# Buckets graph edges into block pairs, then applies four graph layers

A Trainium2 kernel in Tile, and a series of changes to it. Each change is traced through the code, then its result is given.

`bucket_edges` turns each of the 100096 padded edges into a block pair `key` (25 × 25) and a slot within it. It works in 46 chunks of 17 × 128 edges, with one-hot compares on the vector engine and running counts by matmul in PSUM. Each edge becomes a 16-byte record (packed local rows, two weights, a score) that an indirect DMA from GpSimd scatters into the DRAM `table`, which was first filled with padding records. `dense_layers` loads the table, splits field 0 into `keys` and `keyd`, builds 128 × 128 adjacency blocks from one-hot matrices and applies them by matmul through the layers. Tile orders all tile accesses; the scatters are declared independent of each other, and manual dependencies put the padding fill before them and the table load after them. `flag` records whether any slot reached 256.

## The inputs

The reference program's inputs, by name, type and shape:

~~~text
x: float32 [3125, 256]
src: int32 [100000]
dst: int32 [100000]
edge_attr_128: float32 [100000, 128]
edge_weight: float32 [100000]
edge_weight_n2: float32 [100000]
L0_gnn_W1: float32 [256, 256]
L0_gnn_W2: float32 [256, 256]
L1_gnn_Wn: float32 [256, 256]
L1_gnn_bn: float32 [256]
L1_gnn_We: float32 [256, 128]
L1_gnn_be: float32 [256]
L1_gnn_attn: float32 [1, 1, 256]
L2_gnn_gamma: float32 [256]
L2_gnn_beta: float32 [256]
L2_gnn_W_in: float32 [256, 256]
L2_gnn_b_in: float32 [256]
L2_gnn_W_out: float32 [256, 256]
L2_gnn_b_out: float32 [256]
L2_gnn_W_x2i: float32 [512, 512]
L2_gnn_b_x2i: float32 [512]
L2_gnn_W_h2h: float32 [256, 512]
L3_gnn_W_conv: float32 [256, 128]
L3_gnn_b_conv: float32 [128]
L3_gnn_W_lin: float32 [128, 64]
L3_gnn_b_lin: float32 [64]
L3_gnn_W_dec1: float32 [64, 128]
L3_gnn_b_dec1: float32 [128]
L3_gnn_W_dec2: float32 [128, 256]
L3_gnn_b_dec2: float32 [256]
~~~

## The kernel

This version passes the check below. Parts that the changes do not touch are left out, as marked.

~~~python
from contextlib import ExitStack
import concourse.bass as bass
import concourse.tile as tile
from concourse import mybir
from concourse.bass import ds
from concourse._compat import with_exitstack
F32 = mybir.dt.float32
BF = mybir.dt.bfloat16
I32 = mybir.dt.int32
AF = mybir.ActivationFunctionType
OP = mybir.AluOpType
AX = mybir.AxisListType
DVE = mybir.EngineType.DVE
PSUM = bass.MemoryType.PSUM
DATA = mybir.DependencyInfo(mybir.DependencyClass.Sync, mybir.DependencyReason.DATA)
P = 128
PE_ = 125
G = 4
GE = G * P
BIG = 1.0e30
EPS = 1e-5
def row_bcast(vec, parts=P):
    return bass.AP(tensor=vec.tensor, offset=vec.offset, ap=[[0, parts], [1, vec.shape[0]]])
def column(vec):
    return vec.rearrange("(n o) -> n o", o=1)
F16 = mybir.dt.float16
ET = mybir.EngineType
NBK = 25
KB = 26
TB = 2
CH = 17
EC = 782
NCHK = EC // CH
NT = NBK * NBK * TB
TS = NBK * TB
VR = 125
@with_exitstack
def tile_gnn(ctx: ExitStack, tc: tile.TileContext, a: dict, out: bass.AP):
    nc = tc.nc
    top = ctx.enter_context(tc.tile_pool(name="top", bufs=1))
    dram = ctx.enter_context(tc.tile_pool(name="fdram", bufs=1, space=bass.MemoryType.DRAM))
    kept = dict(
        table=dram.tile([P * NT, 4], F32, name="table"),
        xw=dram.tile([P, NBK, 256], F32, name="xw"),
        rows=dram.tile([2, NT, P], BF, name="rows"),
        dinv=top.tile([P, NBK], F32, name="f_dinv"),
        kc=top.tile([P, 1], F32, name="f_kc"),
        flag=top.tile([1, 1], I32, name="f_flag"),
# ... lines 49 to 54 left out
    with cmp.Else():
        b = dict(a)
        E = 100000
# ... lines 58 to 61 left out
def pair(ap, cols):
    p, n = ap.ap[0], ap.ap[1]
    return bass.AP(tensor=ap.tensor, offset=ap.offset, ap=[list(p), list(n), [0, cols // 2], [1, 2]])
def repeat(ap, n):
    p, c = ap.ap[0], ap.ap[1]
    return bass.AP(tensor=ap.tensor, offset=ap.offset, ap=[list(p), [0, n], [2, c[1] // 2], [1, 2]])
def in_pairs(ap):
    return ap.rearrange("p n (c two) -> p n c two", two=2)
@with_exitstack
def bucket_edges(ctx: ExitStack, tc: tile.TileContext, a: dict, kept: dict):
    nc = tc.nc
    one = ctx.enter_context(tc.tile_pool(name="b_one", bufs=1))
    fdram = ctx.enter_context(tc.tile_pool(name="b_dram", bufs=1, space=bass.MemoryType.DRAM))
    ps1 = ctx.enter_context(tc.tile_pool(name="b_ps1", bufs=1, space=PSUM))
    ps2 = ctx.enter_context(tc.tile_pool(name="b_ps2", bufs=2, space=PSUM))
    table = kept["table"]
    iota = one.tile([P, P], F32, name="iota")
    nc.gpsimd.iota(iota, pattern=[[1, P]], base=0, channel_multiplier=0, allow_small_or_imprecise_dtypes=True)
    iota_p = one.tile([P, 1], F32, name="iota_p")
    nc.gpsimd.iota(iota_p, pattern=[[0, 1]], base=0, channel_multiplier=1, allow_small_or_imprecise_dtypes=True)
    iota_b = one.tile([P, P], BF, name="iota_b")
    nc.vector.tensor_copy(iota_b, iota)
    ident = one.tile([P, P], F32, name="ident")
    nc.vector.tensor_scalar(ident, iota, iota_p, None, op0=OP.is_equal)
    ident_b = one.tile([P, P], BF, name="ident_b")
    nc.vector.tensor_copy(ident_b, ident)
    upper = one.tile([P, P], BF, name="upper")
    nc.vector.tensor_scalar(upper, iota, iota_p, None, op0=OP.is_gt)
    ones_b = one.tile([P, 1], BF, name="ones_b")
    nc.vector.memset(ones_b, 1.0)
    first = ExitStack()
    tmp = first.enter_context(tc.tile_pool(name="b_tmp", bufs=1))
    pad = tmp.tile([P, NT, 4], F32, name="pad")
    nc.vector.memset(pad[:, :, 1:3], 0.0)
    nc.vector.memset(pad[:, :, 0], 65535.0)
    nc.vector.memset(pad[:, :, 3], -BIG)
    empty = nc.sync.dma_start(table.rearrange("(p t) w -> p (t w)", p=P), pad.rearrange("p t w -> p (t w)"))
    def divided(v, name):
        n = tmp.tile([P, EC], I32, name="n")
        nc.sync.dma_start(n, v.rearrange("(p c) -> p c", p=P))
        m = tmp.tile([P, EC], I32, name="m")
        nc.vector.tensor_scalar(m, n, 5243.0, None, op0=OP.mult)
        row = tmp.tile([P, EC], I32, name=f"row_{name}")
        nc.vector.tensor_scalar(row, m, 17, None, op0=OP.arith_shift_right)
        odd = tmp.tile([P, EC], I32, name="m")
        nc.vector.tensor_scalar(odd, row, 1, None, op0=OP.bitwise_and)
        b = tmp.tile([P, EC], F32, name="b")
        nc.vector.scalar_tensor_tensor(b, row, -25.0, n, op0=OP.mult, op1=OP.add)
        u = tmp.tile([P, EC], F32, name="u")
        nc.vector.scalar_tensor_tensor(u, b, -12.0, odd, op0=OP.add, op1=OP.mult)
        blk = tmp.tile([P, EC], F32, name=f"blk_{name}")
        nc.vector.scalar_tensor_tensor(blk, u, -2.0, b, op0=OP.mult, op1=OP.add)
        return row, blk
    def doubled(dst, src):
        nc.vector.tensor_copy(dst, src[:, :, None].to_broadcast([P, EC, 2]))
    _, db_t = divided(a["dst_t"], "d")
    _, sb_t = divided(a["src_t"], "s")
    key_row = fdram.tile([P, EC], F16, name="key_row")
    db_row = fdram.tile([P, EC], BF, name="db_row")
    k16 = tmp.tile([P, EC], F16, name="k16")
    nc.vector.scalar_tensor_tensor(k16, db_t, float(NBK), sb_t, op0=OP.mult, op1=OP.add)
    nc.sync.dma_start(key_row, k16)
    d16 = tmp.tile([P, EC], BF, name="d16")
    nc.vector.tensor_copy(d16, db_t)
    nc.sync.dma_start(db_row, d16)
    row_d, db = divided(a["dst"], "d")
    row_s, sb = divided(a["src"], "s")
    kd = one.tile([P, EC, 2, 2], BF, name="kd")
    doubled(kd[:, :, 0, :], db)
    doubled(kd[:, :, 1, :], sb)
    kk = one.tile([P, EC, 2], F16, name="kk")
    key = one.tile([P, EC], F32, name="key")
    nc.vector.scalar_tensor_tensor(key, db, float(NBK), sb, op0=OP.mult, op1=OP.add)
    doubled(kk, key)
    kp = one.tile([P, EC, 2], BF, name="kp")
    doubled(kp, row_d)
    rec = one.tile([P, EC, 4], F32, name="rec")
    nc.vector.scalar_tensor_tensor(rec[:, :, 0], row_s, 256.0, row_d, op0=OP.mult, op1=OP.add)
    for i, n in ((1, "edge_weight"), (2, "edge_weight_n2")):
        w = tmp.tile([P, EC], F32, name="w")
# ... lines 142 to 144 left out
    slots = one.tile([P, EC], F32, name="slots")
    two = ctx.enter_context(tc.tile_pool(name="b_two", bufs=2))
    KD = 2
    attn = one.tile([P, KD], F32, name="attn")
    be = one.tile([P, KD], F32, name="be")
    for t, v in ((attn, a["L1_gnn_attn"].rearrange("o h c -> (o h c)")), (be, a["L1_gnn_be"])):
        nc.scalar.dma_start(t, v.rearrange("(k p) -> p k", p=P))
    we = one.tile([P, KD, P], F32, name="we")
    nc.scalar.dma_start(we, a["L1_gnn_We"].rearrange("(k p) f -> p k f", p=P))
    vps = ps1.tile([P, P + 1], F32, name="vps")
# ... lines 155 to 160 left out
    vb = one.tile([P, P], F32, name="vb")
    nc.scalar.activation(vb, vps[:, :P], AF.Copy)
    nc.scalar.activation(kept["kc"], vps[:, P:], AF.Copy)
    W1 = one.tile([P, KD, 256], F32, name="W1")
    nc.scalar.dma_start(W1, a["L0_gnn_W1"].rearrange("(k p) m -> p k m", p=P))
    def project(b):
        x = two.tile([P, 256], F32, name="x")
        nc.scalar.dma_start(x, a["x_rows"][:, b, :])
        tp = ps1.tile([P, KD, P], F32, name="tp")
        for k in range(KD):
            nc.tensor.transpose(tp[:, k, :], x[:, k * P:(k + 1) * P], ident)
        xT = two.tile([P, KD, P], F32, name="xT")
        nc.scalar.activation(xT, tp, AF.Copy)
        hp = ps1.tile([P, 256], F32, name="hp")
        for k in range(KD):
            nc.tensor.matmul(hp, xT[:, k, :], W1[:, k, :], start=(k == 0), stop=(k == KD - 1))
        h = two.tile([P, 256], F32, name="h")
        nc.scalar.activation(h, hp, AF.Copy)
        nc.sync.dma_start(kept["xw"][:, b, :], h)
    deg = ps1.tile([P, KB], F32, name="deg")
    base = one.tile([KB, KB], BF, name="base")
# ... lines 182 to 185 left out
    W = CH * P
    done = []
    for k in range(NCHK):
        c0 = k * CH
        cs = slice(c0, c0 + CH)
        kr = two.tile([P, CH, P], F16, name="kr")
        nc.sync.dma_start(kr.rearrange("p n c -> p (n c)"), row_bcast(krow[c0 * P:c0 * P + W]))
        dr = two.tile([KB, W], BF, name="dr")
        nc.sync.dma_start(dr, row_bcast(drow[c0 * P:c0 * P + W], KB))
        t = two.tile([P, CH, P], F32, name="ea", bufs=3)
        nc.sync.dma_start(t, ea[:, cs, :])
        oh = two.tile([P, CH, 2, KB], BF, name="oh")
        nc.vector.tensor_tensor(in_pairs(oh.rearrange("p n w c -> p (n w) c")),
                                repeat(iota_b[:, :KB], 2 * CH),
                                pair(kd[:, cs].rearrange("p n w two -> p (n w) two"), KB), op=OP.is_equal)
        cnt = ps2.tile([KB, CH + 1, KB], F32, name="cnt")
        nc.tensor.matmul(cnt, ident_b[:KB, :KB], base[:, None, :].to_broadcast([KB, CH + 1, KB]),
                         start=True, stop=False, skip_group_check=True)
        for c in range(CH):
            nc.tensor.matmul(cnt[:, c + 1:, :], oh[:, c, 0, :],
                             oh[:, c, 1:2, :].to_broadcast([P, CH - c, KB]),
                             start=False, stop=(c == CH - 1), skip_group_check=True)
        pre = two.tile([KB, CH + 1, KB], BF, name="pre")
        nc.scalar.activation(pre, cnt, AF.Copy)
        base = pre[:, CH, :]
        eq = two.tile([P, CH, P], BF, name="eq")
        nc.vector.tensor_tensor(in_pairs(eq), in_pairs(kr), pair(kk[:, cs, :], P), op=OP.is_equal)
        nc.vector.tensor_tensor(eq, eq, upper[:, None, :].to_broadcast([P, CH, P]), op=OP.mult)
        dT = two.tile([KB, W], BF, name="dT")
        nc.vector.tensor_scalar(dT, dr, iota_p[:KB], None, op0=OP.is_equal)
        place = ps2.tile([P, 512], F32, name="place")
# ... lines 217 to 223 left out
        sel = two.tile([P, CH, KB], F32, name="sel")
        nc.vector.tensor_tensor(sel, look, oh[:, :, 1, :], op=OP.mult)
        col = two.tile([P, CH], F32, name="col")
        nc.vector.tensor_reduce(col, sel, axis=AX.X, op=OP.add)
        nc.vector.tensor_tensor(slots[:, cs], col, rank, op=OP.add)
        ov = two.tile([P, CH], F32, name="ov")
        nc.vector.tensor_scalar(ov, slots[:, cs], float(TB * P), float(P * NT * P), op0=OP.is_ge, op1=OP.mult)
        s_i = two.tile([P, CH], I32, name="s_i")
        nc.vector.tensor_tensor(s_i, slots[:, cs], ov, op=OP.add)
        hi = two.tile([P, CH], I32, name="hi")
        nc.vector.tensor_scalar(hi, s_i, 7, None, op0=OP.arith_shift_right)
        lo = two.tile([P, CH], I32, name="lo")
        nc.vector.tensor_scalar(lo, s_i, P - 1, None, op0=OP.bitwise_and)
        r = two.tile([P, CH], F32, name="r")
        nc.vector.scalar_tensor_tensor(r, lo, float(NT), hi, op0=OP.mult, op1=OP.add)
        row = two.tile([P, CH], I32, name="row")
        nc.vector.scalar_tensor_tensor(row, key[:, cs], float(TB), r, op0=OP.mult, op1=OP.add)
        m = two.tile([P, CH, P], F32, name="eam")
        nc.vector.tensor_tensor(m, t, vb[:, None, :].to_broadcast([P, CH, P]), op=OP.mult)
        nc.vector.tensor_reduce(rec[:, cs, 3], m, axis=AX.X, op=OP.add)
        for c in range(CH):
            i = nc.gpsimd.indirect_dma_start(
                out=table, out_offset=bass.IndirectOffsetOnAxis(ap=row[:, c:c + 1], axis=0),
                in_=rec[:, c0 + c, :], in_offset=None, bounds_check=P * NT - 1, oob_is_err=False)
            tc.declare_no_dep(i.ins, group="scatter", reason="rows differ")
            tc.add_manual_dep(i.ins, empty.ins.name, DATA, reason="it fills a row")
            tc.add_to_no_dep_group("scatter", i.ins)
            done.append(i.ins.name)
        op = two.tile([P, CH, P], BF, name="op")
        nc.vector.tensor_tensor(in_pairs(op), repeat(iota_b, CH), pair(kp[:, cs, :], P), op=OP.is_equal)
        for c in range(CH):
            nc.tensor.matmul(deg, op[:, c, :], oh[:, c, 0, :], start=(k == 0 and c == 0),
# ... lines 256 to 260 left out
    d = one.tile([P, NBK], F32, name="degs")
# ... lines 262 to 264 left out
    last = one.tile([P, 1], F32, name="last")
    nc.vector.tensor_reduce(last, slots, axis=AX.X, op=OP.max)
    lt = ps1.tile([P, 256], F32, name="hp")
    nc.tensor.transpose(lt[:1, :P], last, ident)
    lm = one.tile([1, 1], F32, name="lm")
    nc.vector.tensor_reduce(lm, lt[:1, :P], axis=AX.X, op=OP.max)
    nc.vector.tensor_scalar(kept["flag"], lm, float(TB * P), None, op0=OP.is_ge)
@with_exitstack
def dense_layers(ctx: ExitStack, tc: tile.TileContext, a: dict, out: bass.AP, kept: dict):
    nc = tc.nc
    N, D = 3125, 256
    KD = 2
    keep = ctx.enter_context(tc.tile_pool(name="d_keep", bufs=1))
    wk = ctx.enter_context(tc.tile_pool(name="d_wk", bufs=2))
    dram = ctx.enter_context(tc.tile_pool(name="d_dram", bufs=1, space=bass.MemoryType.DRAM))
    psT = ctx.enter_context(tc.tile_pool(name="d_psT", bufs=1, space=PSUM))
    psM = ctx.enter_context(tc.tile_pool(name="d_psM", bufs=1, space=PSUM))
    psB = ctx.enter_context(tc.tile_pool(name="d_psB", bufs=3, space=PSUM))
    psA = ctx.enter_context(tc.tile_pool(name="d_psA", bufs=2, space=PSUM))
    psL = ctx.enter_context(tc.tile_pool(name="d_psL", bufs=1, space=PSUM))
    dinv = kept["dinv"]
    slabs = dram.tile([NBK, P, NBK * P], BF, name="slabs")
    rows = kept["rows"]
    iota = keep.tile([P, P], F32, name="iota")
    nc.gpsimd.iota(iota, pattern=[[1, P]], base=0, channel_multiplier=0, allow_small_or_imprecise_dtypes=True)
    iota_p = keep.tile([P, 1], F32, name="iota_p")
    nc.gpsimd.iota(iota_p, pattern=[[0, 1]], base=0, channel_multiplier=1, allow_small_or_imprecise_dtypes=True)
    iota_b = keep.tile([P, P], BF, name="iota_b")
    nc.vector.tensor_copy(iota_b, iota)
    ident = keep.tile([P, P], F32, name="ident")
    nc.vector.tensor_scalar(ident, iota, iota_p, None, op0=OP.is_equal)
    ident_b = keep.tile([P, P], BF, name="ident_b")
    nc.vector.tensor_copy(ident_b, ident)
    valid = keep.tile([P, P], F32, name="valid")
    nc.vector.tensor_scalar(valid, iota_p.to_broadcast([P, P]), float(VR), None, op0=OP.is_lt)
    mbig = keep.tile([P, 1], F32, name="mbig")
    nc.vector.memset(mbig, -BIG)
    keyd = keep.tile([P, NT, 2], BF, name="keyd")
    keys = keep.tile([P, NT, 2], BF, name="keys")
    q = keep.tile([P, NT], F32, name="q")
    with tc.tile_pool(name="d_rec", bufs=1) as pool:
        rec = pool.tile([P, NT, 4], F32, name="rec")
        load = nc.sync.dma_start(rec.rearrange("p t w -> p (t w)"),
                                 kept["table"].rearrange("(p t) w -> p (t w)", p=P))
        for name in kept["done"]:
            tc.add_manual_dep(load.ins, name, DATA, reason="it reads all rows")
        both = pool.tile([P, NT], I32, name="both")
        nc.vector.tensor_copy(both, rec[:, :, 0])
        t = pool.tile([P, NT], I32, name="t")
        nc.vector.tensor_scalar(t, both, 8, None, op0=OP.arith_shift_right)
        nc.vector.tensor_copy(keys, t[:, :, None].to_broadcast([P, NT, 2]))
        t = pool.tile([P, NT], I32, name="t2")
        nc.vector.tensor_scalar(t, both, 255, None, op0=OP.bitwise_and)
        nc.vector.tensor_copy(keyd, t[:, :, None].to_broadcast([P, NT, 2]))
        nc.scalar.activation(q, rec[:, :, 3], AF.Copy)
        for i, k in enumerate((keys, keyd)):
            for t0 in range(0, NT, VR):
                p = psT.tile([P, P], BF, name="tp")
                nc.tensor.transpose(p[:VR, :], k[:, t0:t0 + VR, 0], ident_b)
                y = pool.tile([P, P], BF, name="rowt", bufs=3)
                nc.scalar.activation(y[:VR], p[:VR, :], AF.Copy)
                nc.sync.dma_start(rows[i, t0:t0 + VR, :], y[:VR])
    x = keep.tile([P, NBK, D], F32, name="x")
    nc.sync.dma_start(x, a["x_rows"])
    stats = keep.tile([P, NBK, 2], F32, name="stats")
    rstd = keep.tile([P, NBK], F32, name="rstd")
    def weight(pool, v, name):
        k, m = v.shape
        t = pool.tile([P, k // P, m], F32, name=name)
        nc.scalar.dma_start(t, v.rearrange("(k p) m -> p k m", p=P))
        return t
    def bias(pool, v, name):
        t = pool.tile([P, v.shape[0]], F32, name=name)
        nc.scalar.dma_start(t, row_bcast(v))
        return t
    def transposed(srcs):
        t = wk.tile([P, 6, P], F32, name="xT")
        for i in range(0, len(srcs), 4):
            n = min(4, len(srcs) - i)
            p = psT.tile([P, 4, P], F32, name="tp")
            for j in range(n):
                nc.tensor.transpose(p[:, j, :], srcs[i + j], ident)
            nc.scalar.activation(t[:, i:i + n, :], p[:, :n, :], AF.Copy)
        return t
    def halves(v):
        return [v[:, k * P:(k + 1) * P] for k in range(D // P)]
    def product(lhs, w, m):
        p = psM.tile([P, 512], F32, name="mm")
        for i, (l, r) in enumerate(zip(lhs, w)):
            nc.tensor.matmul(p[:, :m], l, r, start=(i == 0), stop=(i == len(w) - 1))
        return p[:, :m]
    def project(v, w, m):
        t = transposed(halves(v))
        return product([t[:, k, :] for k in range(KD)], [w[:, k, :] for k in range(KD)], m)
    def norm_stats(b):
        st = wk.tile([P, 6], F32, name="st")
        nc.vector.bn_stats(st, x[:, b, :])
        nc.vector.bn_aggr(stats[:, b, :], st)
    def norm_apply():
        nc.vector.tensor_scalar(rstd, stats[:, :, 1], EPS, None, op0=OP.add)
        nc.scalar.activation(rstd, rstd, AF.Sqrt)
        nc.vector.reciprocal(rstd, rstd)
        for b in range(NBK):
            nc.vector.tensor_scalar(x[:, b, :], x[:, b, :], stats[:, b, 0:1], rstd[:, b:b + 1],
                                    op0=OP.subtract, op1=OP.mult)
    def split(dst, src, shape):
        nc.scalar.activation(dst[0], src, AF.Copy)
        r = wk.tile(shape, F32, name="split")
        nc.vector.tensor_tensor(r, src, dst[0], op=OP.subtract)
        nc.scalar.activation(dst[1], r, AF.Copy)
        nc.vector.tensor_tensor(dst[2], r, dst[1], op=OP.subtract)
    here = {}
    HALF = (13, 12)
    def halves_of(b, major):
        o = 0
        for n in HALF:
            if major:
                yield o, n, slice((b * NBK + o) * TB, (b * NBK + o + n) * TB)
            else:
                yield o, n, None
            o += n
    def keys_of(k, b, o, n, major):
        if major:
            return k[:, (b * NBK + o) * TB:(b * NBK + o + n) * TB, :]
        return None
    def onehot(key, n, name, bufs=2):
        t = here["oh"].tile([P, HALF[0] * TB, P], BF, name=name, bufs=bufs)
        nc.vector.tensor_tensor(in_pairs(t[:, :n, :]), repeat(iota_b, n), pair(key, P), op=OP.is_equal)
        return t
    def build_slab(dst, b, o, n, stat, movs, self_loops=False):
        for g in range(0, n, 4):
            w = min(4, n - g)
            p = psB.tile([P, 4, P], F32, name="slab")
# ... lines 398 to 407 left out
    def apply_parts(slab, parts, m):
        p = psA.tile([P, 512], F32, name="acc")
        for s in range(NBK):
            for k in range(3):
                nc.tensor.matmul(p[:, :m], slab[:, s, :], parts[:, s, k, :m],
                                 start=(s == 0 and k == 0), stop=(s == NBK - 1 and k == 2))
        return p[:, :m]
    def load_slab(b):
        s = here["oh"].tile([P, NBK, P], BF, name="slab_b", bufs=3)
        nc.sync.dma_start(s, slabs[b].rearrange("p (s d) -> p s d", d=P))
        return s
    with tc.tile_pool(name="layer0", bufs=1) as pool, tc.tile_pool(name="d_oh0", bufs=2) as here["oh"]:
        W2 = weight(pool, a["L0_gnn_W2"], "W2")
        H = [pool.tile([P, NBK, 3, D], BF, name=f"H{i}") for i in range(2)]
        for b in range(NBK):
            y = wk.tile([P, D], F32, name="tmp")
            nc.sync.dma_start(y, kept["xw"][:, b, :])
            h = wk.tile([P, D], F32, name="tmp2")
            nc.scalar.activation(h, y, AF.Copy, scale=dinv[:, b:b + 1])
            split([H[0][:, b, i, :] for i in range(3)], h, [P, D])
        for b in range(NBK):
            slab = here["oh"].tile([P, NBK, P], BF, name="slab_b", bufs=3)
# ... lines 430 to 438 left out
            y = wk.tile([P, D], F32, name="tmp")
            nc.scalar.activation(y, p, AF.Relu, scale=dinv[:, b:b + 1])
            p = project(y, W2, D)
            h = wk.tile([P, D], F32, name="tmp2")
# ... lines 443 to 449 left out
    def weights_split(pool, tmp, w, n, name, bufs=1):
        t = pool.tile([P, 3, n, 2], BF, name=name, bufs=bufs) if isinstance(name, str) else name
        r = tmp.tile([P, 2, n], F32, name="split_r", bufs=bufs)
        hi, lo = r[:, 0, :], r[:, 1, :]
        tw = lambda v: v[:, :, None].to_broadcast([P, n, 2])
        nc.vector.tensor_copy(t[:, 0], tw(w))
        nc.vector.tensor_tensor(hi, w, t[:, 0, :, 0], op=OP.subtract)
        nc.vector.tensor_copy(t[:, 1], tw(hi))
        nc.vector.tensor_tensor(lo, hi, t[:, 1, :, 0], op=OP.subtract)
        nc.vector.tensor_copy(t[:, 2], tw(lo))
        return t
    def record_field(pool, i):
        t = pool.tile([P, NT], F32, name=f"field{i}")
        with tc.tile_pool(name="d_rec2", bufs=1) as tmp:
            rec = tmp.tile([P, NT, 4], F32, name="rec")
            nc.sync.dma_start(rec.rearrange("p t w -> p (t w)"), kept["table"].rearrange("(p t) w -> p (t w)", p=P))
            nc.scalar.activation(t, rec[:, :, i], AF.Copy)
        return t
    def weighted(oh, w3, n):
        r = []
        for k in range(3):
            t = here["oh"].tile([P, HALF[0] * TB, P], BF, name="wo", bufs=4)
            nc.vector.tensor_tensor(in_pairs(t[:, :n, :]), in_pairs(oh[:, :n, :]), pair(w3(k), P), op=OP.mult)
            r.append(t)
        return r
    def apply_f32(slab, H, m):
        p = psA.tile([P, 512], F32, name="acc")
        for s in range(NBK):
            nc.tensor.matmul(p[:, :m], slab[:, s, :], H[:, s, :m], start=(s == 0), stop=(s == NBK - 1))
        return p[:, :m]
    with tc.tile_pool(name="layer1", bufs=1) as pool, tc.tile_pool(name="d_oh1", bufs=2) as here["oh"]:
        WnT, bn = weight(pool, a["WnT"], "WnT"), bias(pool, a["L1_gnn_bn"], "bn")
        attn_r = bias(pool, a["L1_gnn_attn"].rearrange("o h c -> (o h c)"), "attn_r")
        H = pool.tile([P, NBK, D + 1], F32, name="H")
        nc.vector.memset(H[:, :, D:], 1.0)
        s1 = pool.tile([P, NBK], F32, name="s1")
        for b in range(NBK):
            p = project(x[:, b, :], WnT, D)
            nc.vector.tensor_add(H[:, b, :D], p, bn)
            m = wk.tile([P, D], F32, name="tmp")
# ... lines 490 to 492 left out
        s1p = pool.tile([P, NBK, 3], BF, name="s1p")
        split([s1p[:, :, i] for i in range(3)], s1, [P, NBK])
        den = pool.tile([P, NBK], F32, name="den")
        def turned(i, b):
            r = pool.tile([P, TS * P], BF, name="turn", bufs=2)
            nc.sync.dma_start(r, row_bcast(rows[i, b * TS:(b + 1) * TS, :].rearrange("t c -> (t c)")))
            nc.vector.tensor_scalar(r, r, iota_p, None, op0=OP.is_equal)
            return r
        for b in range(NBK):
            ts = slice(b * TS, (b + 1) * TS)
            oT = turned(0, b)
            look = psL.tile([P, TS, 3], F32, name="look")
# ... lines 505 to 507 left out
            sc = pool.tile([P, TS], F32, name="sc", bufs=2)
# ... lines 509 to 511 left out
            best = pool.tile([P, P], F32, name="best", bufs=2)
# ... lines 513 to 515 left out
            for n in HALF:
# ... lines 517 to 519 left out
                off = here["oh"].tile([P, HALF[0] * TB, P], BF, name="off", bufs=1)
# ... lines 521 to 525 left out
            bt = psT.tile([P, P], F32, name="tp")
            nc.tensor.transpose(bt, best, ident)
            top = pool.tile([P, 1], F32, name="nmax", bufs=2)
            nc.vector.tensor_reduce(top, bt, axis=AX.X, op=OP.max)
            topp = pool.tile([P, 3], BF, name="topp", bufs=2)
            split([topp[:, i:i + 1] for i in range(3)], top, [P, 1])
            oT = turned(1, b)
            look = psL.tile([P, TS, 3], F32, name="look")
# ... lines 534 to 536 left out
            mx = pool.tile([P, TS], F32, name="mx", bufs=2)
# ... lines 538 to 541 left out
            slab = pool.tile([P, NBK, P], F32, name="slab_f", bufs=2)
            o = 0
            for n, od in zip(HALF, ods):
                t0 = b * TS + o * TB
                os = onehot(keys[:, t0:t0 + n * TB, :], n * TB, "os")
                wo = weighted(od, lambda k: w[:, k, o * TB:(o + n) * TB, :], n * TB)
                build_slab(slab, b, o, n, os, wo)
                o += n
            p = apply_f32(slab, H, D + 1)
            nc.vector.tensor_scalar(den[:, b:b + 1], p[:, D:], 1e-16, None, op0=OP.add)
            nc.vector.reciprocal(den[:, b:b + 1], den[:, b:b + 1])
            y = wk.tile([P, D], F32, name="tmp")
# ... lines 554 to 557 left out
    with tc.tile_pool(name="layer2", bufs=1) as pool:
        hd = dram.tile([P, NBK, D], F32, name="hd")
        hn = dram.tile([P, NBK, D], F32, name="hn")
        F = pool.tile([P, NBK, D], F32, name="F")
        a_in = dram.tile([P, NBK, D], F32, name="a_in")
        with tc.tile_pool(name="layer2a", bufs=1) as pa:
# ... lines 564 to 566 left out
            mean_ps = psM.tile([P, 512], F32, name="mm")
            for b in range(NBK):
                nc.tensor.matmul(mean_ps[:, :D], valid, x[:, b, :], start=(b == 0), stop=(b == NBK - 1))
            mean = pa.tile([P, D], F32, name="mean")
            nc.vector.tensor_scalar(mean, mean_ps[:, :D], 1.0 / N, None, op0=OP.mult)
            var_ps = psM.tile([P, 512], F32, name="mm")
            for b in range(NBK):
                nc.vector.tensor_sub(F[:, b, :], x[:, b, :], mean)
                y = wk.tile([P, D], F32, name="tmp")
                nc.scalar.activation(y, F[:, b, :], AF.Square)
                nc.tensor.matmul(var_ps[:, :D], valid, y, start=(b == 0), stop=(b == NBK - 1))
            scl = pa.tile([P, D], F32, name="scl")
# ... lines 579 to 582 left out
            for b in range(NBK):
                h = wk.tile([P, D], F32, name="tmp")
# ... lines 585 to 591 left out
                y = wk.tile([P, D], F32, name="tmp2")
                nc.vector.tensor_add(y, p, b_out)
                nc.sync.dma_start(hd[:, b, :], y)
        def aggregate(b, stat, mov, w3, H):
            slab = here["oh"].tile([P, NBK, P], F32, name="slab_f", bufs=2)
            o = 0
            for n in HALF:
                os = onehot(stat(o, n), n * TB, "os")
                od = onehot(mov(o, n), n * TB, "od")
                wo = weighted(od, w3(o, n), n * TB)
                build_slab(slab, b, o, n, os, wo)
                o += n
            return apply_f32(slab, H, D)
        with tc.tile_pool(name="layer2b", bufs=1) as pb:
            w3 = pb.tile([P, 3, NT, 2], BF, name="w3")
            with tc.tile_pool(name="layer2t", bufs=1) as pt:
                weights_split(pt, pt, record_field(pt, 1), NT, w3)
            oh2 = ExitStack()
            here["oh"] = oh2.enter_context(tc.tile_pool(name="d_oh2b", bufs=2))
            for b in range(NBK):
                cut = lambda k: (lambda o, n: k[:, (b * NBK + o) * TB:(b * NBK + o + n) * TB, :])
                p = aggregate(b, cut(keys), cut(keyd), lambda o, n: (lambda k: cut(w3[:, k])(o, n)), F)
                y = wk.tile([P, D], F32, name="tmp")
# ... lines 615 to 617 left out
        with tc.tile_pool(name="layer2c", bufs=1) as pb:
            nc.sync.dma_start(F, hd)
            turned_k = []
            for k, nm in ((keys, "keys"), (keyd, "keyd")):
                t = pb.tile([P, NT, 2], BF, name=nm + "_t")
                nc.vector.tensor_copy(t.rearrange("p (s d j) two -> p d s (j two)", d=NBK, j=TB),
                                      k.rearrange("p (d s j) two -> p d s (j two)", s=NBK, j=TB))
                turned_k.append(t)
            keys_t, keyd_t = turned_k
            w3 = pb.tile([P, 3, NT, 2], BF, name="w3")
            with tc.tile_pool(name="layer2u", bufs=1) as pt:
                ow_t = pt.tile([P, NT], F32, name="ow_t")
# ... lines 630 to 635 left out
            here["oh"] = oh2.enter_context(tc.tile_pool(name="d_oh2c", bufs=2))
            for b in range(NBK):
                cut = lambda k: (lambda o, n: k[:, (b * NBK + o) * TB:(b * NBK + o + n) * TB, :])
                p = aggregate(b, cut(keyd_t), cut(keys_t), lambda o, n: (lambda k: cut(w3[:, k])(o, n)), F)
                y = wk.tile([P, D], F32, name="tmp")
                nc.scalar.activation(y, p, AF.Copy)
                h = wk.tile([P, D], F32, name="tmp2")
                nc.sync.dma_start(h, hn[:, b, :])
                ai = wk.tile([P, D], F32, name="tmp3")
# ... lines 645 to 648 left out
                y = pb.tile([P, 2 * D], F32, name="gate", bufs=2)
# ... lines 650 to 659 left out
    with tc.tile_pool(name="layer3", bufs=1) as pool, tc.tile_pool(name="d_oh3", bufs=2) as here["oh"]:
# ... lines 661 to 664 left out
        for n in ("W_lin", "W_dec1", "W_dec2", "b_lin", "b_dec1"):
            v = a["L3_gnn_" + n]
            v = v if n[0] == "W" else column(v)
            w[n] = pool.tile(list(v.shape), F32, name=n)
            nc.scalar.dma_start(w[n], v)
        H = pool.tile([P, NBK, 3, H0], BF, name="H3")
        for b in range(NBK):
            p = project(x[:, b, :], W_conv, H0)
            h = wk.tile([P, D], F32, name="tmp2")
            nc.scalar.activation(h[:, :H0], p, AF.Copy, scale=dinv[:, b:b + 1])
            split([H[:, b, i, :] for i in range(3)], h[:, :H0], [P, H0])
        for b in range(NBK):
            p = apply_parts(load_slab(b), H, H0)
            y = wk.tile([P, D], F32, name="tmp")
            nc.vector.scalar_tensor_tensor(y[:, :H0], p, dinv[:, b:b + 1], b_conv, op0=OP.mult, op1=OP.add)
            p = psT.tile([P, 4, P], F32, name="tp")
            nc.tensor.transpose(p[:, 0, :], y[:, :H0], ident)
            t = pool.tile([P, 3, P], F32, name="dec", bufs=3)
            nc.scalar.activation(t[:, 0, :], p[:, 0, :], AF.Relu)
            p = psM.tile([P, 512], F32, name="mm")
            nc.tensor.matmul(p[:H1, :P], w["W_lin"], t[:, 0, :], start=True, stop=True)
            nc.scalar.activation(t[:H1, 1, :], p[:H1, :P], AF.Identity, bias=w["b_lin"])
            p = psM.tile([P, 512], F32, name="mm")
# ... lines 688 to 700 left out
def general_path(ctx: ExitStack, tc: tile.TileContext, a: dict, out: bass.AP):
    nc = tc.nc
    x_in = a["x"]
    N, D = x_in.shape
    E = a["src"].shape[0]
    NB = -(-N // P)
    C = E // PE_
    assert C * PE_ == E
    CK = 100
    NCH = C // CK
    assert NCH * CK == C
    W = min(4, NCH) * CK
    assert C % W == 0
    NG = (E + NB * (GE - 1)) // GE
    T = NG * G
    NP = NB * P
    LAST = N - (NB - 1) * P
    ED = a["edge_attr_128"].shape[1]
    KD = D // P
    keep = ctx.enter_context(tc.tile_pool(name="keep", bufs=1))
    dram = ctx.enter_context(tc.tile_pool(name="dram", bufs=1, space=bass.MemoryType.DRAM))
    iota_row = keep.tile([P, P], F32, name="iota_row")
    nc.gpsimd.iota(iota_row, pattern=[[1, P]], base=0, channel_multiplier=0,
                   allow_small_or_imprecise_dtypes=True)
    iota_p = keep.tile([P, 1], F32, name="iota_p")
    nc.gpsimd.iota(iota_p, pattern=[[0, 1]], base=0, channel_multiplier=1,
                   allow_small_or_imprecise_dtypes=True)
    ident = keep.tile([P, P], F32, name="ident")
    nc.vector.tensor_scalar(ident, iota_row, iota_p, None, op0=OP.is_equal)
    upper = keep.tile([P, P], BF, name="upper")
    nc.vector.tensor_scalar(upper, iota_row, iota_p, None, op0=OP.is_gt)
    ones_bf = keep.tile([P, P], BF, name="ones_bf")
    nc.vector.memset(ones_bf, 1.0)
    ones_f = keep.tile([P, P], F32, name="ones_f")
    nc.vector.memset(ones_f, 1.0)
    valid = keep.tile([P, 1], F32, name="valid")
    nc.vector.tensor_scalar(valid, iota_p, float(LAST), None, op0=OP.is_lt)
    dinv = keep.tile([P, NB], F32, name="dinv")
    S = {}
    for k in ("dst", "src"):
        S[k] = dict(
            rec=keep.tile([P, T, 4], F32, name=f"rec_{k}"),
            bk=keep.tile([P, NG], F32, name=f"bk_{k}"),
            bki=keep.tile([1, NG], I32, name=f"bki_{k}"),
            dram=dram.tile([P * T, 4], F32, name=f"recd_{k}"),
        )
    with tc.tile_pool(name="srt", bufs=1) as srt, \
            tc.tile_pool(name="edg", bufs=2) as edg, \
            tc.tile_pool(name="psS", bufs=1, space=PSUM) as psS:
        def ints(v, name):
            t = srt.tile([PE_, C], I32, name=name)
            nc.sync.dma_start(t, v.rearrange("(p c) -> p c", p=PE_))
            return t
# ... lines 754 to 756 left out
        for k, v in (("dst", a["edge_weight"]), ("src", a["edge_weight_n2"])):
            wts[k] = srt.tile([PE_, C], F32, name=f"w_{k}")
            nc.scalar.dma_start(wts[k], v.rearrange("(p c) -> p c", p=PE_))
        pad = srt.tile([P, T, 4], F32, name="pad")
# ... lines 761 to 766 left out
        iota_g = srt.tile([P, NG], F32, name="iota_g")
        nc.gpsimd.iota(iota_g, pattern=[[1, NG]], base=0, channel_multiplier=0,
                       allow_small_or_imprecise_dtypes=True)
        def positions(k, key):
            hi_i = srt.tile([PE_, C], I32, name="hi_i")
            nc.vector.tensor_scalar(hi_i, key, 7, None, op0=OP.arith_shift_right)
            hi_f = srt.tile([PE_, C], F32, name="hi_f")
            nc.vector.tensor_copy(hi_f, hi_i)
            lo_i = srt.tile([PE_, C], I32, name="lo_i")
            nc.vector.tensor_scalar(lo_i, key, P - 1, None, op0=OP.bitwise_and)
            lo_f = srt.tile([PE_, C], F32, name=f"lo_{k}")
            nc.vector.tensor_copy(lo_f, lo_i)
            oh = srt.tile([PE_, NB, C], BF, name="oh")
            for b in range(NB):
                nc.vector.tensor_scalar(oh[:, b, :], hi_f, float(b), None, op0=OP.is_equal)
            cnt_ps = psS.tile([CK, NCH, NB], F32, name="cnt_ps")
# ... lines 783 to 786 left out
            cnt = srt.tile([CK, NCH, NB], BF, name="cnt")
            nc.scalar.activation(cnt, cnt_ps, AF.Copy)
            before = psS.tile([CK, NCH, NB], F32, name="before")
# ... lines 790 to 795 left out
            total = psS.tile([P, NB], F32, name="total")
# ... lines 797 to 799 left out
            ng_i = srt.tile([P, NB], I32, name="ng_i")
            nc.vector.tensor_scalar(ng_i, total, float(GE - 1), None, op0=OP.add)
            ng_s = srt.tile([P, NB], I32, name="ng_s")
            nc.vector.tensor_scalar(ng_s, ng_i, 9, None, op0=OP.arith_shift_right)
            ng_f = srt.tile([P, NB], F32, name="ng_f")
            nc.vector.tensor_copy(ng_f, ng_s)
            ends = [srt.tile([P, NB], F32, name=f"ends{i}") for i in range(2)]
# ... lines 807 to 812 left out
            first = srt.tile([P, NB], F32, name="first")
            nc.vector.tensor_sub(first, cur, ng_f)
            nc.vector.tensor_scalar(first, first, float(GE), None, op0=OP.mult)
            base = srt.tile([CK, NCH, NB], F32, name="base")
# ... lines 817 to 822 left out
            pos = srt.tile([PE_, C], F32, name="pos")
            for h in range(C // W):
                sl = slice(h * W, (h + 1) * W)
                for b in range(NB):
                    pp = psS.tile([PE_, 512], F32, name="pp", bufs=2)
# ... lines 828 to 836 left out
                    else:
                        sel = srt.tile([PE_, W], F32, name="sel", bufs=2)
                        nc.vector.tensor_tensor(sel, oh[:, b, sl], pp[:, :W], op=OP.mult)
                        nc.vector.tensor_add(pos[:, sl], pos[:, sl], sel)
            pos_i = srt.tile([PE_, C], I32, name="pos_i")
            nc.vector.tensor_copy(pos_i, pos)
            t_i = srt.tile([PE_, C], I32, name="t_i")
            nc.vector.tensor_scalar(t_i, pos_i, 7, None, op0=OP.arith_shift_right)
            k_i = srt.tile([PE_, C], I32, name="k_i")
            nc.vector.tensor_scalar(k_i, pos_i, P - 1, None, op0=OP.bitwise_and)
            row = srt.tile([PE_, C], I32, name=f"row_{k}")
            nc.vector.scalar_tensor_tensor(row, k_i, float(T), t_i, op0=OP.mult, op1=OP.add)
            return lo_f, oh, row
        def records(k, lo_f, idx, score):
            rec = srt.tile([PE_, C, 4], F32, name=f"recs_{k}")
            nc.vector.tensor_copy(rec[:, :, 0], lo_f)
            nc.vector.tensor_copy(rec[:, :, 1].bitcast(I32), idx)
            nc.vector.tensor_copy(rec[:, :, 2], wts[k])
            if score is None:
                nc.gpsimd.memset(rec[:, :, 3], 0.0)
            else:
                nc.vector.tensor_copy(rec[:, :, 3], score)
            return rec
        def scatter(k, rec, row):
            done = []
            for c in range(C):
# ... lines 863 to 866 left out
                tc.add_manual_dep(i.ins, S[k]["empty"].ins.name, DATA, reason="it fills a row")
# ... lines 868 to 871 left out
            for name in done:
                tc.add_manual_dep(load.ins, name, DATA, reason="it reads all rows")
# ... lines 874 to 877 left out
        deg_ps = psS.tile([P, NB], F32, name="deg_ps")
        for c in range(C):
            ol = edg.tile([PE_, P], BF, name="ol", bufs=4)
            nc.vector.tensor_scalar(ol, iota_row[:PE_], lo_f[:, c:c + 1], None, op0=OP.is_equal)
            nc.tensor.matmul(deg_ps, ol, oh[:, :, c], start=(c == 0), stop=(c == C - 1))
        deg = srt.tile([P, NB], F32, name="deg")
# ... lines 884 to 886 left out
        attn = srt.tile([P, KD], F32, name="attn")
        be = srt.tile([P, KD], F32, name="be")
        for t, v in ((attn, a["L1_gnn_attn"].rearrange("o h c -> (o h c)")), (be, a["L1_gnn_be"])):
            nc.sync.dma_start(t, v.rearrange("(k p) -> p k", p=P))
        we = srt.tile([P, KD, ED], F32, name="we")
        nc.sync.dma_start(we, a["L1_gnn_We"].rearrange("(k p) f -> p k f", p=P))
        vps = psS.tile([P, ED + 1], F32, name="vps")
# ... lines 894 to 899 left out
        vb = srt.tile([P, ED + 1], F32, name="vb")
        nc.scalar.activation(vb, vps, AF.Copy)
        q = srt.tile([PE_, C], F32, name="q")
        ea = a["edge_attr_128"].rearrange("(p c) f -> p c f", p=PE_)
        CC = 10
        for c0 in range(0, C, CC):
            t = edg.tile([PE_, CC, ED], F32, name="ea", bufs=3)
            nc.sync.dma_start(t, ea[:, c0:c0 + CC, :])
            m = edg.tile([PE_, CC, ED], F32, name="eam")
# ... lines 909 to 913 left out
    big = ctx.enter_context(tc.tile_pool(name="big", bufs=1))
    wk = ctx.enter_context(tc.tile_pool(name="wk", bufs=3))
    gat = ctx.enter_context(tc.tile_pool(name="gat", bufs=4))
    psT = ctx.enter_context(tc.tile_pool(name="psT", bufs=2, space=PSUM))
    psM = ctx.enter_context(tc.tile_pool(name="psM", bufs=2, space=PSUM))
    psA = ctx.enter_context(tc.tile_pool(name="psA", bufs=3, space=PSUM))
    x = big.tile([P, NB, D], F32, name="x")
# ... lines 921 to 924 left out
    def weight(pool, v, name):
        k, m = v.shape
        t = pool.tile([P, k // P, m], F32, name=name)
        nc.scalar.dma_start(t, v.rearrange("(k p) m -> p k m", p=P))
        return t
    def bias(pool, v, name):
        t = pool.tile([P, v.shape[0]], F32, name=name)
        nc.scalar.dma_start(t, row_bcast(v))
        return t
    accA = big.tile([P, NB, D + 1], F32, name="accA")
    stats = big.tile([P, NB, 2], F32, name="stats")
    rstd = big.tile([P, NB], F32, name="rstd")
    def transposed(srcs):
        t = wk.tile([P, 6, P], F32, name="xT")
        for i in range(0, len(srcs), 4):
            n = min(4, len(srcs) - i)
            p = psT.tile([P, 4, P], F32, name="tp")
            for j in range(n):
                nc.tensor.transpose(p[:, j, :], srcs[i + j], ident)
            nc.scalar.activation(t[:, i:i + n, :], p[:, :n, :], AF.Copy)
        return t
    def halves(v):
        return [v[:, k * P:(k + 1) * P] for k in range(D // P)]
    def product(lhs, w, m):
        p = psM.tile([P, 512], F32, name="mm")
        for i, (l, r) in enumerate(zip(lhs, w)):
            nc.tensor.matmul(p[:, :m], l, r, start=(i == 0), stop=(i == len(w) - 1))
        return p[:, :m]
    def project(v, w, m):
        t = transposed(halves(v))
        return product([t[:, k, :] for k in range(KD)], [w[:, k, :] for k in range(KD)], m)
    def aggregate(table, s, m, acc, weight_of):
        flat = acc.rearrange("p b m -> p (b m)")
        width = acc.shape[2]
        waiting = []
        def add():
            g, ps = waiting.pop(0)
            r = nc.values_load(s["bki"][0:1, g:g + 1], engines=[DVE], min_val=0, max_val=NB - 1,
                               skip_runtime_bounds_check_because="it counts block ends, of which there are NB - 1")
            o = flat[:, ds(r * width, m)]
            nc.vector.tensor_add(o, o, ps[:, :m])
        for g in range(NG):
            rows = gat.tile([P, G, D + 1], F32, name="rows")
            oh = gat.tile([P, G, P], F32, name="ohs")
            ps = psA.tile([P, 512], F32, name="agg")
            for j in range(G):
                t = g * G + j
                nc.gpsimd.indirect_dma_start(
                    out=rows[:, j, :m], out_offset=None, in_=table,
                    in_offset=bass.IndirectOffsetOnAxis(ap=s["rec"][:, t, 1:2].bitcast(I32), axis=0))
                w = weight_of(t)
                if w is None:
                    nc.vector.tensor_scalar(oh[:, j, :], iota_row, s["rec"][:, t, 0:1], None, op0=OP.is_equal)
                else:
                    nc.vector.tensor_scalar(oh[:, j, :], iota_row, s["rec"][:, t, 0:1], w,
                                            op0=OP.is_equal, op1=OP.mult)
            for j in range(G):
                nc.tensor.matmul(ps[:, :m], oh[:, j, :], rows[:, j, :m], start=(j == 0), stop=(j == G - 1))
            waiting.append((g, ps))
            if len(waiting) > 2:
                add()
        while waiting:
            add()
    def norm_stats(b):
        st = wk.tile([P, 6], F32, name="st")
        nc.vector.bn_stats(st, x[:, b, :])
        nc.vector.bn_aggr(stats[:, b, :], st)
    def norm_apply():
        nc.vector.tensor_scalar(rstd, stats[:, :, 1], EPS, None, op0=OP.add)
        nc.scalar.activation(rstd, rstd, AF.Sqrt)
        nc.vector.reciprocal(rstd, rstd)
        for b in range(NB):
            nc.vector.tensor_scalar(x[:, b, :], x[:, b, :], stats[:, b, 0:1], rstd[:, b:b + 1],
                                    op0=OP.subtract, op1=OP.mult)
    def conv_table(v, w, m, name):
        tb = dram.tile([NP, m], F32, name=name)
        for b in range(NB):
            p = project(v[:, b, :D], w, m)
            nc.scalar.activation(accA[:, b, :m], p, AF.Copy, scale=dinv[:, b:b + 1])
            nc.sync.dma_start(tb[b * P:(b + 1) * P, :], accA[:, b, :m])
        return tb
# ... lines 1006 to 1018 left out
    def attention(pool):
# ... lines 1020 to 1023 left out
        s1 = pool.tile([P, NB], F32, name="s1")
        tb = dram.tile([NP, D + 1], F32, name="tb2")
        s1d = dram.tile([NP, 1], F32, name="s1d")
        nc.vector.memset(accA[:, :, D:], 1.0)
        for b in range(NB):
            p = project(x[:, b, :], WnT, D)
            nc.vector.tensor_add(accA[:, b, :D], p, bn)
            m = wk.tile([P, D], F32, name="tmp")
# ... lines 1032 to 1035 left out
        score = pool.tile([P, T], F32, name="score")
# ... lines 1037 to 1042 left out
        NT = -(-T // P)
        dT = pool.tile([P, NT, 2, P], F32, name="dT")
        for c in range(NT):
            n = min(P, T - c * P)
            p = psT.tile([P, 4, P], F32, name="tp")
# ... lines 1048 to 1050 left out
        gmax = pool.tile([P, NG], F32, name="gmax")
        for g in range(NG):
            sums = pool.tile([P, G, P], F32, name="sums", bufs=3)
            for hf in range(2):
                p = psA.tile([P, 2, 2, P], F32, name="agg")
# ... lines 1056 to 1064 left out
        nmax = pool.tile([P, NB], F32, name="nmax")
        msel = pool.tile([P, NG], F32, name="msel")
        nc.vector.memset(msel, 0.0)
        for b in range(NB):
            u = pool.tile([P, NG], F32, name="u", bufs=2)
# ... lines 1070 to 1072 left out
            v = pool.tile([P, NG], F32, name="v", bufs=2)
            nc.vector.tensor_scalar(v, s["bk"], float(b), nmax[:, b:b + 1], op0=OP.is_equal, op1=OP.mult)
            nc.vector.tensor_add(msel, msel, v)
        for c in range(NT):
            n = min(P, T - c * P)
            pm = psM.tile([P, 512], F32, name="mm")
            for g in range(c * P // G, (c * P + n) // G):
                p = psA.tile([P, G, P], F32, name="agg")
# ... lines 1081 to 1084 left out
                oT = pool.tile([P, G, P], F32, name="sums", bufs=3)
# ... lines 1086 to 1094 left out
        den = pool.tile([P, NB], F32, name="den")
        nc.vector.tensor_scalar(den, accA[:, :, D], 1e-16, None, op0=OP.add)
        nc.vector.reciprocal(den, den)
        for b in range(NB):
            y = wk.tile([P, D], F32, name="tmp")
# ... lines 1100 to 1103 left out
    def gated_step(pool):
# ... lines 1105 to 1109 left out
        def node_sum(ps, b, v):
            o = ones_f if b < NB - 1 else valid.to_broadcast([P, P])
            nc.tensor.matmul(ps[:, :D], o, v, start=(b == 0), stop=(b == NB - 1))
        mean_ps = psM.tile([P, 512], F32, name="mm")
        for b in range(NB):
            node_sum(mean_ps, b, x[:, b, :])
        mean = pool.tile([P, D], F32, name="mean")
        nc.vector.tensor_scalar(mean, mean_ps[:, :D], 1.0 / N, None, op0=OP.mult)
        h = pool.tile([P, NB, D], F32, name="h")
        var_ps = psM.tile([P, 512], F32, name="mm")
        for b in range(NB):
            nc.vector.tensor_sub(h[:, b, :], x[:, b, :], mean)
            y = wk.tile([P, D], F32, name="tmp")
            nc.scalar.activation(y, h[:, b, :], AF.Square)
            node_sum(var_ps, b, y)
        scl = pool.tile([P, D], F32, name="scl")
# ... lines 1126 to 1129 left out
        tin = dram.tile([NP, D], F32, name="tb3")
        tout = dram.tile([NP, D], F32, name="tb4")
        for b in range(NB):
# ... lines 1133 to 1135 left out
            for tb, w, bb in ((tin, W_in, b_in), (tout, W_out, b_out)):
                p = product([t[:, k, :] for k in range(KD)], [w[:, k, :] for k in range(KD)], D)
                y = wk.tile([P, D], F32, name="tmp")
                nc.vector.tensor_add(y, p, bb)
                nc.sync.dma_start(tb[b * P:(b + 1) * P, :], y)
        accB = pool.tile([P, NB, D], F32, name="accB")
# ... lines 1142 to 1145 left out
        for b in range(NB):
# ... lines 1147 to 1149 left out
            y = pool.tile([P, 2 * D], F32, name="gate", bufs=2)
# ... lines 1151 to 1153 left out
            d = wk.tile([P, D], F32, name="tmp")
# ... lines 1155 to 1160 left out
    def convolution_and_decoder(pool):
# ... lines 1162 to 1165 left out
        for n in ("W_lin", "W_dec1", "W_dec2", "b_lin", "b_dec1"):
            v = a["L3_gnn_" + n]
            v = v if n[0] == "W" else column(v)
            w[n] = pool.tile(list(v.shape), F32, name=n)
# ... lines 1170 to 1172 left out
        for b in range(NB):
            y = wk.tile([P, D], F32, name="tmp")
            nc.vector.scalar_tensor_tensor(y[:, :H0], accA[:, b, :H0], dinv[:, b:b + 1], b_conv,
                                           op0=OP.mult, op1=OP.add)
            p = psT.tile([P, 4, P], F32, name="tp")
            nc.tensor.transpose(p[:, 0, :], y[:, :H0], ident)
            t = pool.tile([P, 3, P], F32, name="dec", bufs=3)
            nc.scalar.activation(t[:, 0, :], p[:, 0, :], AF.Relu)
            p = psM.tile([P, 512], F32, name="mm")
            nc.tensor.matmul(p[:H1, :P], w["W_lin"], t[:, 0, :], start=True, stop=True)
            nc.scalar.activation(t[:H1, 1, :], p[:H1, :P], AF.Identity, bias=w["b_lin"])
            p = psM.tile([P, 512], F32, name="mm")
# ... lines 1185 to 1194 left out
    for n, layer in enumerate((two_convolutions, attention, gated_step, convolution_and_decoder)):
        with tc.tile_pool(name=f"layer{n}", bufs=1) as pool:
# ... lines 1197 to 1215 left out
def build(arrays):
    import concourse.bacc as bacc
    nc = bacc.Bacc("TRN2", target_bir_lowering=False, num_devices=1)
    given, args = {}, {}
    for name, v in laid_out(arrays).items():
        given[f"in_{name}"] = v
        args[name] = nc.dram_tensor(f"in_{name}", v.shape, mybir.dt.from_np(v.dtype), kind="ExternalInput").ap()
    out = nc.dram_tensor("out_0", arrays["x"].shape, F32, kind="ExternalOutput").ap()
    with tile.TileContext(nc) as tc:
        tile_gnn(tc, args, out)
    return nc, given
def kernel(**inputs):
    from concourse.bass_utils import run_bass_kernel_spmd as run
    nc, given = build(inputs)
    return run(nc, [given], core_ids=[0]).results[0]["out_0"]
~~~

## The check

Each version is built for the chip and then run in the instruction-level simulator with its race detector on. The run must end, and the outputs must be finite and agree with the reference within bounds. A version can fail by a data race (a PSUM bank conflict among them), a semaphore race, a deadlock, NaN or inf, wrong values, a read of memory that it has not written, or a refusal by the build. The simulator fills memory that was never written with NaN and refuses most reads of bytes that still belong to an earlier tile. Tile gives a tile its slot at its first write; tiles of one tag take their slots in the order in which the code first writes them, while other ready work may be reordered; a deadlock over slots is found when the kernel is built.

## Change 1, to the kernel above

~~~diff
--- before.py
+++ after.py
@@ -226,10 +226,8 @@
         col = two.tile([P, CH], F32, name="col")
         nc.vector.tensor_reduce(col, sel, axis=AX.X, op=OP.add)
         nc.vector.tensor_tensor(slots[:, cs], col, rank, op=OP.add)
-        ov = two.tile([P, CH], F32, name="ov")
-        nc.vector.tensor_scalar(ov, slots[:, cs], float(TB * P), float(P * NT * P), op0=OP.is_ge, op1=OP.mult)
         s_i = two.tile([P, CH], I32, name="s_i")
-        nc.vector.tensor_tensor(s_i, slots[:, cs], ov, op=OP.add)
+        nc.vector.tensor_scalar(s_i, slots[:, cs], float(TB * P - 1), None, op0=OP.min)
         hi = two.tile([P, CH], I32, name="hi")
         nc.vector.tensor_scalar(hi, s_i, 7, None, op0=OP.arith_shift_right)
         lo = two.tile([P, CH], I32, name="lo")
@@ -244,7 +242,7 @@
         for c in range(CH):
             i = nc.gpsimd.indirect_dma_start(
                 out=table, out_offset=bass.IndirectOffsetOnAxis(ap=row[:, c:c + 1], axis=0),
-                in_=rec[:, c0 + c, :], in_offset=None, bounds_check=P * NT - 1, oob_is_err=False)
+                in_=rec[:, c0 + c, :], in_offset=None)
             tc.declare_no_dep(i.ins, group="scatter", reason="rows differ")
             tc.add_manual_dep(i.ins, empty.ins.name, DATA, reason="it fills a row")
             tc.add_to_no_dep_group("scatter", i.ins)
~~~

The offset `ov` that moved overflowing slots past the end of `table` is replaced by a minimum of `slots` with `TB * P - 1`, and the scatter loses its bounds check. Two things are to be checked: whether every index in `row`, padding edges included, lies within the `P * NT` rows of `table`, and whether rows written within the `scatter` group are distinct wherever the result is used.

`divided` computes `row` as n // 25 and `b` as the remainder, 0 to 24, and `blk` is `b` or 24 − `b`. Padding edges, whose ids are not printed, pass through the same lines; for any id below 3200 the product `n * 5243` stays below 2^24 and is exact, so `key` lies in 0 to 624. `slots` is a sum of counts and never negative, so the minimum keeps `s_i` in 0 to 255, `hi` in 0 to 1 and `lo` in 0 to 127. The index `lo * 1250 + key * 2 + hi` is at most 158750 + 1248 + 1 = 159999, and `table` has 160000 rows. No index needs a bounds check.

`slots` adds a running count per key to a rank, so edges of one key hold different slots, and each (key, slot) below 256 maps to its own row. The minimum alters a value only from 256 upward, where edges then share slot 255 and one writer's data stays. `last` is still reduced from the unclamped `slots`, and `flag` is set by `is_ge` 256. A shared row therefore exists only in a table that `flag` marks as overflowed; otherwise the minimum changes nothing and all rows differ.

Verdict: it passes the check.

Result: the version passed the check.

## Change 2, to the kernel above

~~~diff
--- before.py
+++ after.py
@@ -93,7 +93,7 @@
     tmp = first.enter_context(tc.tile_pool(name="b_tmp", bufs=1))
     pad = tmp.tile([P, NT, 4], F32, name="pad")
     nc.vector.memset(pad[:, :, 1:3], 0.0)
-    nc.vector.memset(pad[:, :, 0], 65535.0)
+    nc.vector.memset(pad[:, :, 0].bitcast(I32), -1)
     nc.vector.memset(pad[:, :, 3], -BIG)
     empty = nc.sync.dma_start(table.rearrange("(p t) w -> p (t w)", p=P), pad.rearrange("p t w -> p (t w)"))
     def divided(v, name):
~~~

Field 0 of `pad` is filled with the int32 value -1 through a bitcast instead of the fp32 value 65535.0. Two things are to be checked: whether the copy of `rec[:, :, 0]` into `both` reads empty rows in the format in which `pad` wrote them, and whether the resulting `keys` and `keyd` let empty rows contribute nothing.

`dense_layers` runs `nc.vector.tensor_copy(both, rec[:, :, 0])` with an F32 source and an I32 destination, so it converts a floating-point value. The memset writes the integer −1, the bits 0xFFFFFFFF, which as fp32 are a NaN. Writer and reader of field 0 now disagree about the format of an empty row.

Were the bits themselves shifted and masked, `keys` would be −1 and `keyd` 255, and neither occurs in `iota_b`. That decoding never takes place, because the copy is handed a NaN and not the number −1.

The fault comes earlier, in `pad` itself. `pad` is an F32 tile, and field 0 of all 128 × 1250 records is NaN when the `empty` DMA reads it. Every scatter depends on `empty`, and `load` depends on every scatter, so this read precedes the copy into `both`. The simulator meets non-finite fp32 data in `pad` there. On a chip the DMA would move the bytes unharmed, and the conversion of NaN in the copy would remain.

Verdict: it produces NaN or inf.

Result: the version produced NaN or inf.

~~~text
NonfiniteError: pad_94 has 160000 nan elements, 25%
~~~

## Change 3, to the kernel above

~~~diff
--- before.py
+++ after.py
@@ -308,13 +308,11 @@
                                  kept["table"].rearrange("(p t) w -> p (t w)", p=P))
         for name in kept["done"]:
             tc.add_manual_dep(load.ins, name, DATA, reason="it reads all rows")
-        both = pool.tile([P, NT], I32, name="both")
-        nc.vector.tensor_copy(both, rec[:, :, 0])
         t = pool.tile([P, NT], I32, name="t")
-        nc.vector.tensor_scalar(t, both, 8, None, op0=OP.arith_shift_right)
+        nc.vector.tensor_scalar(t, rec[:, :, 0].bitcast(I32), 8, None, op0=OP.arith_shift_right)
         nc.vector.tensor_copy(keys, t[:, :, None].to_broadcast([P, NT, 2]))
         t = pool.tile([P, NT], I32, name="t2")
-        nc.vector.tensor_scalar(t, both, 255, None, op0=OP.bitwise_and)
+        nc.vector.tensor_scalar(t, rec[:, :, 0].bitcast(I32), 255, None, op0=OP.bitwise_and)
         nc.vector.tensor_copy(keyd, t[:, :, None].to_broadcast([P, NT, 2]))
         nc.scalar.activation(q, rec[:, :, 3], AF.Copy)
         for i, k in enumerate((keys, keyd)):
~~~

The copy into `both` is removed, and the shift and mask in `dense_layers` read field 0 of `rec` as int32 through a bitcast. Two things are to be checked: whether the bits that `bucket_edges` writes into `rec[:, :, 0]` are the integer that the shift and mask take apart, and whether empty rows holding 65535.0 decode to keys that contribute nothing.

`nc.vector.scalar_tensor_tensor(rec[:, :, 0], row_s, 256.0, row_d, ...)` writes to an F32 view, so field 0 holds the fp32 encoding of `row_s * 256 + row_d`. The scatter and `load` carry those bits unchanged, and the shift and mask now take the encoding apart. With `row_s` 1 and `row_d` 2 the value is 258.0, bits 0x43810000: the shift gives 4423936 and the mask 0. Any packed value below 65536 has at most 16 significant bits, so its low eight bits are zero and `keyd` is 0 for every edge. Any value from 1.0 upward yields a `keys` of at least 0x3F8000, or 4161536. Only 0.0 decodes correctly.

An empty row, 0x477FFF00, decodes to 4685823 and 0; its one-hot of `keys` is zero, so it contributes nothing.

Real edges now meet the same end. `onehot` compares `keys` with 0 to 127 and finds no match, so every edge other than those packed as 0.0 vanishes from the blocks. The sums remain finite, but neighbours are missing from every layer, and `out` holds wrong values.

Verdict: it gives wrong values.

Result: the version gave wrong values.

~~~text
output 0 (3125, 256): relative error 4.438e-01 (under 2e-2 is asked for); farthest at (2482, 231): 1.1319013833999634 for 4.938737869262695
~~~

## Change 4, to the kernel above

~~~diff
--- before.py
+++ after.py
@@ -136,7 +136,7 @@
     kp = one.tile([P, EC, 2], BF, name="kp")
     doubled(kp, row_d)
     rec = one.tile([P, EC, 4], F32, name="rec")
-    nc.vector.scalar_tensor_tensor(rec[:, :, 0], row_s, 256.0, row_d, op0=OP.mult, op1=OP.add)
+    nc.vector.scalar_tensor_tensor(rec[:, :, 0].bitcast(I32), row_s, 256.0, row_d, op0=OP.mult, op1=OP.add)
     for i, n in ((1, "edge_weight"), (2, "edge_weight_n2")):
         w = tmp.tile([P, EC], F32, name="w")
         nc.scalar.dma_start(w, a[n].rearrange("(p c) -> p c", p=P))
~~~

In `bucket_edges`, field 0 of `rec` is written as int32 through a bitcast instead of as fp32. Two things are to be checked: whether the copy of `rec[:, :, 0]` into `both` reads that field in the format in which it is written, and whether scattered rows and the rows still holding `pad` values both decode to the intended `keys` and `keyd`.

The write now leaves the integer `row_s * 256 + row_d` in field 0, at most 31868 for nodes below 3125. The tiles and `table` are F32 throughout, so the scatter and `load` move those bits unchanged. In `dense_layers`, `nc.vector.tensor_copy(both, rec[:, :, 0])` has an F32 source and an I32 destination and converts by value. Read as fp32, the integer 31868 is the subnormal 31868 × 2^-149, about 4.5e-41, and it converts to 0. The reader's format is not the writer's.

Rows still holding `pad` values contain 65535.0, which converts to 65535 and decodes to 255 and 255; these match nothing in 0 to 127. Every scattered row has 0 in `both`, so its `keys` and `keyd` are both 0.

Each real edge of a block pair is thus counted as running from local row 0 to local row 0. The other rows receive no neighbours, and row 0 receives the weight of them all. Nothing becomes infinite or NaN by this decoding, but the aggregated sums are wrong, and so is `out`.

Verdict: it gives wrong values.

Result: the version gave wrong values.

~~~text
output 0 (3125, 256): relative error 4.538e-01 (under 2e-2 is asked for); farthest at (11, 216): -0.5920202136039734 for 4.973028182983398
~~~
